# A change to a kernel

A Trainium2 kernel in Tile. Each change is traced through the code before it is run; then its result is given, and at the end why.

## The inputs

From the reference program:

~~~python
kernel_name = 'mk_adaln_d2_jaxref_r8_fb59f9'
~~~

The reference program's inputs, by name, type and shape:

~~~text
L0_attn_x: float32 [32, 256, 128]
L0_attn_w_dk: float32 [128, 128]
L0_attn_b_dk: float32 [128]
L0_attn_w_dv: float32 [128, 128]
L0_attn_b_dv: float32 [128]
L0_attn_w_uk: float32 [128, 128]
L0_attn_b_uk: float32 [128]
L0_attn_w_uv: float32 [128, 128]
L0_attn_b_uv: float32 [128]
L0_attn_w_o: float32 [128, 128]
L0_attn_b_o: float32 [128]
L0_ffn_gate_w: float32 [128, 8]
L0_ffn_w1: float32 [8, 128, 512]
L0_ffn_w2: float32 [8, 512, 128]
L0_ffn_w3: float32 [8, 128, 512]
L0_c: float32 [32, 128]
L0_wmod: float32 [128, 768]
L1_attn_in_proj_w: float32 [512, 128]
L1_attn_out_proj_w: float32 [128, 256]
L1_attn_conv_w_f: float32 [256, 4]
L1_attn_conv_b_f: float32 [256]
L1_attn_x_proj_w_f: float32 [40, 256]
L1_attn_dt_w_f: float32 [256, 8]
L1_attn_dt_b_f: float32 [256]
L1_attn_A_log_f: float32 [256, 16]
L1_attn_D_f: float32 [256]
L1_attn_conv_w_b: float32 [256, 4]
L1_attn_conv_b_b: float32 [256]
L1_attn_x_proj_w_b: float32 [40, 256]
L1_attn_dt_w_b: float32 [256, 8]
L1_attn_dt_b_b: float32 [256]
L1_attn_A_log_b: float32 [256, 16]
L1_attn_D_b: float32 [256]
L1_attn_ln1_g: float32 [128]
L1_attn_ln1_b: float32 [128]
L1_attn_ln_g: float32 [128]
L1_attn_ln_b: float32 [128]
L1_attn_kan_coef: float32 [2, 128, 128, 8]
L1_ffn_gate_w: float32 [128, 8]
L1_ffn_gate_b: float32 [8]
L1_ffn_w1: float32 [8, 128, 512]
L1_ffn_b1: float32 [8, 512]
L1_ffn_w2: float32 [8, 512, 128]
L1_ffn_b2: float32 [8, 128]
L1_c: float32 [32, 128]
L1_wmod: float32 [128, 768]
~~~

## The kernel

This version passes the check below. Parts that the changes do not touch are left out, as marked.

~~~python
import itertools
import math
from contextlib import ExitStack
import numpy as np
import concourse.bacc as bacc
import concourse.bass as bass
import concourse.tile as tile
from concourse import mybir
from concourse.bass_utils import run_bass_kernel_spmd
from concourse.masks import make_identity, make_upper_triangular
F32 = mybir.dt.float32
U32 = mybir.dt.uint32
AF = mybir.ActivationFunctionType
ALU = mybir.AluOpType
AX = mybir.AxisListType
PSUM = bass.MemoryType.PSUM
DRAM = bass.MemoryType.DRAM
P = 128
D = 128
T = 256
H = 16
DH = 8
HP = 32
E = 8
FF = 512
NF = FF // P
CAP = 80
# ... lines 28 to 34 stand in the diff
ROW = 2 * FF + NF * D
DI = 256
NB = DI // P
# ... lines 38 to 44 left out
MOD = 6 * D
SA, CA, GA, SB, CB, GB = range(6)
ROUND = 12582912.0
BIG = 1.0e30
MANUAL = {mybir.EngineType.PE, mybir.EngineType.Activation, mybir.EngineType.DVE, mybir.EngineType.Pool}
TURN = 6.283185
COLS = {}
for _name, _n in (
    ("b_dk", 1), ("b_dv", 1),
# ... lines 54 to 59 left out
def body(ctx: ExitStack, tc: tile.TileContext, a: dict, out: bass.AP):
    nc = tc.nc
    n_b = a["x"].shape[0]
    n_t = n_b * T // P
    n_p = n_b // 2
    def pool(stack, name, bufs=1, space=None):
        return stack.enter_context(tc.tile_pool(name=name, bufs=bufs, **({"space": space} if space else {})))
# ... lines 67 to 69 left out
    ident = const.tile([P, P], F32, tag="ident", name="ident")
    make_identity(nc, ident)
    mhalf = const.tile([P, 4], F32, tag="mhalf", name="mhalf")
# ... lines 73 to 77 left out
    def col(name, i=0, n=1):
        at = COLS[name][0] + i
        return cols[:, at : at + n]
    iota_e = const.tile([P, E], F32, tag="iota_e", name="iota_e")
    nc.gpsimd.iota(iota_e[:], pattern=[[1, E]], base=0, channel_multiplier=0, allow_small_or_imprecise_dtypes=True)
    xs = []
# ... lines 84 to 88 left out
    mods = []
    with ExitStack() as st:
        mp = pool(st, "modp", 2)
        mps = pool(st, "modps", 2, PSUM)
        for layer in range(2):
            wmod = mp.tile([P, MOD], F32, tag="wmod", name="wmod")
            nc.sync.dma_start(wmod[:], a[f"wmod{layer}"])
            cT = mp.tile([P, n_b], F32, tag="cT", name="cT")
            nc.sync.dma_start(cT[:], a[f"cT{layer}"])
            sc = mp.tile([P, n_b], F32, tag="sc", name="sc")
            nc.scalar.activation(sc[:], cT[:], AF.Silu)
            mod = mp.tile([n_b, MOD], F32, tag="mod", name="mod")
            for half in range(2):
                ps = mps.tile([n_b, MOD // 2], F32, tag="ps", name="ps")
                cut = slice(half * MOD // 2, (half + 1) * MOD // 2)
                nc.tensor.matmul(ps[:], sc[:], wmod[:, cut], start=True, stop=True)
                nc.vector.tensor_copy(mod[:, cut], ps[:])
            for which in (CA, CB):
                cut = mod[:, which * D : (which + 1) * D]
                nc.vector.tensor_scalar(cut, cut, 1.0, None, ALU.add)
            for which in (GA, GB):
                cut = mod[:, which * D : (which + 1) * D]
                sign = mp.tile([n_b, D], F32, tag="sign", name="sign")
                nc.vector.tensor_scalar(sign[:], cut, 0.0, 2.0, ALU.is_ge, ALU.mult)
                nc.vector.tensor_scalar(sign[:], sign[:], -1.0, None, ALU.add)
                size = mp.tile([n_b, D], F32, tag="size", name="size")
                nc.scalar.activation(size[:], cut, AF.Abs)
                nc.vector.tensor_scalar(size[:], size[:], 0.25, None, ALU.max)
                nc.vector.tensor_tensor(cut, sign[:], size[:], ALU.mult)
# ... lines 118 to 136 stand in the diff
    def tiles(t, n):
        return t.rearrange("p (b t) d -> p b t d", b=n)
    def transposed(ps, src, n):
        for t in range(n):
            nc.tensor.transpose(ps[:, t * P : (t + 1) * P], src[:, t, :], ident[:])
    names, named = itertools.count(), ""
    def over_e(v, n):
        return v.unsqueeze(2).to_broadcast([P, n, E])
    def restart(prefix):
        nonlocal names, named
        names, named = itertools.count(), prefix
    def wide(pl, n=n_t):
        k = f"{named}w{next(names)}"
        return pl.tile([P, n, E], F32, tag=k, name=k)
    def thin(pl, n=n_t):
        k = f"{named}t{next(names)}"
        return pl.tile([P, n], F32, tag=k, name=k)
    def first_max(pl, v, n=n_t):
        m = thin(pl, n)
        nc.vector.tensor_reduce(m[:], v[:], AX.X, ALU.max)
        eq = wide(pl, n)
        nc.vector.tensor_tensor(eq[:], v[:], over_e(m[:], n), ALU.is_equal)
        at = wide(pl, n)
        nc.vector.tensor_scalar(at[:], eq[:], -float(E), float(E), ALU.mult, ALU.add)
        nc.vector.tensor_tensor(at[:], at[:], iota_e[:].unsqueeze(1).to_broadcast([P, n, E]), ALU.add)
        first = thin(pl, n)
        nc.vector.tensor_reduce(first[:], at[:], AX.X, ALU.min)
        nc.vector.tensor_tensor(eq[:], at[:], over_e(first[:], n), ALU.is_equal)
        return m, eq
    upper = const.tile([P, P], F32, tag="upper", name="upper")
# ... lines 167 to 175 stand in the diff
        nc.vector.tensor_copy(tots[:], ps[:].rearrange("p (t e) -> p e t", e=E))
        cont = pl.tile([P, E, n], F32, tag=f"cont{k}", name=f"cont{k}")
        nc.gpsimd.memset(cont[:], 1.0)
        nc.gpsimd.memset(cont[:, :, 0:1], 0.0)
        so_far = pl.tile([P, E, n], F32, tag=f"sofar{k}", name=f"sofar{k}")
        nc.vector.tensor_tensor_scan(
            so_far[:].rearrange("p e t -> p (e t)"),
            cont[:].rearrange("p e t -> p (e t)"),
            tots[:].rearrange("p e t -> p (e t)"),
            0.0,
            ALU.mult,
# ... lines 187 to 193 stand in the diff
    n_blocks = 2 * n_tok // BR + E - 1
    layer0 = ctx.enter_context(ExitStack())
    rc = pool(layer0, "r_const")
    rh = pool(layer0, "r_h")
    rt = pool(layer0, "r_t")
    rs = pool(layer0, "r_s", 2)
    gate0 = rc.tile([P, E], F32, tag="gate0", name="gate0")
# ... lines 201 to 205 left out
    blank = rc.tile([P, FILL, WID], F32, tag="blank", name="blank")
    nc.gpsimd.memset(blank[:], 0.0)
    nc.gpsimd.memset(blank[:, :, D : D + 1], float(4 * n_tok))
    def blanked(part, parts):
        n = room // P // FILL // parts
        flat = rows_in[0:room, :].rearrange("(p a k) w -> p a (k w)", p=P, k=FILL)
        ins = nc.scalar.dma_start(
            flat[:, part * n : (part + 1) * n, :],
            blank[:].rearrange("p k w -> p (k w)").unsqueeze(1).to_broadcast([P, n, FILL * WID]),
        )
        blanks.append(ins.ins.name)
        if part == 0:
            nc.scalar.dma_start(rows_in[room:, :].rearrange("(p k) w -> p k w", k=2), blank[:, 0:2, :])
    ids = rc.tile([P, n_t], F32, tag="ids", name="ids")
    nc.gpsimd.iota(ids[:], pattern=[[P, n_t]], base=0, channel_multiplier=1, allow_small_or_imprecise_dtypes=True)
    ids2 = rc.tile([P, n_t], F32, tag="ids2", name="ids2")
    nc.gpsimd.tensor_scalar(ids2[:], ids[:], float(n_tok), None, ALU.add)
    filled = rc.tile([P, E], F32, tag="filled", name="filled")
    nc.gpsimd.iota(
        filled[:], pattern=[[n_tok, E]], base=-1, channel_multiplier=0, allow_small_or_imprecise_dtypes=True
    )
# ... lines 227 to 233 stand in the diff
        for b in blanks if group == "in" else ():
            tc.add_manual_dep(ins, b, sync, reason="blank rows first")
        groups[group].append(ins.name)
# ... lines 237 to 243 stand in the diff
        lg = rt.tile([P, n, E], F32, tag=k + "lg", name="lg")
        for i in range(n // 4):
            p = first // 2 + i
            mod = rs.tile([P, 2, 2 * D], F32, tag="mod", name="mod")
# ... lines 248 to 265 stand in the diff
                )
            nc.vector.tensor_copy(lg[:, 4 * i : 4 * i + 4, :].rearrange("p t e -> p (t e)"), ps[:, : 4 * E])
            yield
        restart(k)
        mag = wide(rt, n)
        nc.scalar.activation(mag[:], lg[:], AF.Abs)
        def multiplier(to, m, base):
            far = wide(rt, n)
            nc.vector.tensor_tensor(far[:], mag[:], over_e(m[:], n), ALU.max)
            diff = wide(rt, n)
            nc.vector.tensor_tensor(diff[:], lg[:], over_e(m[:], n), ALU.subtract)
            nc.vector.scalar_tensor_tensor(far[:], far[:], 0.02, diff[:], ALU.mult, ALU.add)
            nc.vector.tensor_scalar(far[:], far[:], 0.0, None, ALU.is_ge)
            ex = wide(rt, n)
            nc.vector.tensor_tensor(ex[:], base[:], over_e(m[:], n), ALU.subtract)
            nc.scalar.activation(ex[:], ex[:], AF.Exp)
            nc.vector.tensor_tensor(ex[:], ex[:], far[:], ALU.mult)
            tot = thin(rt, n)
            nc.vector.tensor_reduce(tot[:], ex[:], AX.X, ALU.add)
            nc.vector.reciprocal(to, tot[:])
        of_t = slice(2 * first, 2 * first + n)
        for to, of in zip(hs, (ids, ids2)):
            nc.gpsimd.tensor_copy(to[:, :, D], of[:, of_t])
        m1, hot1 = first_max(rt, lg, n)
        yield
        multiplier(hs[0][:, :, D + 1], m1, lg)
        yield
        rest = wide(rt, n)
        nc.vector.tensor_scalar(rest[:], hot1[:], -BIG, None, ALU.mult)
        nc.vector.tensor_tensor(rest[:], rest[:], lg[:], ALU.add)
        m2, hot2 = first_max(rt, rest, n)
        yield
        multiplier(hs[1][:, :, D + 1], m2, rest)
# ... lines 299 to 305 stand in the diff
        nc.vector.tensor_tensor(
            at[:], before[:].rearrange("p e t -> p t e"), within.rearrange("p (t e) -> p t e", e=E), ALU.add
        )
        rows_at = []
        for i, hot_i in enumerate((hot1, hot2)):
            nc.vector.tensor_tensor(hot_i[:], hot_i[:], at[:], ALU.mult)
            row = thin(rt, n)
            nc.vector.tensor_reduce(row[:], hot_i[:], AX.X, ALU.add)
            row_u = rt.tile([P, n], U32, tag=f"{k}row{i}", name=f"{k}row{i}")
            nc.vector.tensor_copy(row_u[:], row[:])
            rows_at.append(row_u)
        yield
        for t in range(n):
            for row_u, h in zip(rows_at, hs):
# ... lines 320 to 324 left out
                )
            yield
    with ExitStack() as st:
# ... lines 328 to 496 stand in the diff
                )
# ... lines 498 to 533 stand in the diff
        op = pool(st, "b_op", 4)
        ps_m = pool(st, "b_psm", 2, PSUM)
        ps_h = pool(st, "b_psh", 2, PSUM)
        ps_o = pool(st, "b_pso", 2, PSUM)
# ... lines 538 to 541 left out
            iota_k[:], pattern=[[1, n_blocks]], base=0, channel_multiplier=0, allow_small_or_imprecise_dtypes=True
        )
        empty = bc.tile([P, E], F32, tag="empty", name="empty")
# ... lines 545 to 551 stand in the diff
        nc.vector.tensor_tensor(blocks[:], filled[:], empty[:], ALU.subtract)
        nc.vector.tensor_scalar(blocks[:], blocks[:], 1.0 / BR, 0.5 - 0.5 / BR, ALU.mult, ALU.add)
        nc.vector.tensor_scalar(blocks[:], blocks[:], ROUND, None, ALU.add)
# ... lines 555 to 558 left out
        nc.vector.tensor_tensor(
            past[:],
            iota_k[:].unsqueeze(2).to_broadcast([P, n_blocks, E]),
            upto[:].unsqueeze(1).to_broadcast([P, n_blocks, E]),
            ALU.is_ge,
        )
        of = thin(bc, n_blocks)
        nc.vector.tensor_reduce(of[:], past[:], AX.X, ALU.add)
        nc.vector.tensor_tensor(past[:], past[:], blocks[:].unsqueeze(1).to_broadcast([P, n_blocks, E]), ALU.mult)
        at = thin(bc, n_blocks)
        nc.vector.tensor_reduce(at[:], past[:], AX.X, ALU.add)
        nc.vector.tensor_tensor(at[:], iota_k[:], at[:], ALU.subtract)
        nc.vector.tensor_scalar(at[:], at[:], float(P), None, ALU.mult)
        nc.vector.scalar_tensor_tensor(at[:], of[:], float(n_tok // 2), at[:], ALU.mult, ALU.add)
        nc.vector.tensor_scalar(at[:], at[:], float(room // 2), iota_p[:], ALU.min, ALU.add)
# ... lines 574 to 587 left out
        for j in range(n_blocks):
# ... lines 589 to 610 left out
            hT = bp.tile([P, BR], F32, tag="hT", name="hT")
# ... lines 612 to 625 left out
            for t in range(2):
                for c in range(NF):
                    f = 2 * FF + c * D
                    nc.tensor.matmul(
# ... lines 630 to 634 left out
                        skip_group_check=True,
# ... lines 636 to 656 left out
    rt = pool(ctx, "d_rt")
    def choose(c, bank):
# ... lines 659 to 675 left out
        _, hot = first_max(rt, pr, n)
        flat_hot = hot[:].rearrange("p t e -> p (t e)")
        yield
        ps = bank()
# ... lines 680 to 696 left out
        before = rt.tile([P, n, E], F32, tag="before", name="before")
        nc.vector.tensor_tensor(before[:].rearrange("p t e -> p e t"), upto[:], tots[:], ALU.subtract)
        yield
        ps = bank()
        nc.tensor.matmul(ps[:, :P], flat_hot, upper[:], start=True, stop=False, skip_group_check=True)
        nc.tensor.matmul(
# ... lines 703 to 707 left out
            skip_group_check=True,
# ... lines 709 to 715 left out
    with ExitStack() as st:
        wc = pool(st, "wc")
        sp = pool(st, "c_sp", 2)
# ... lines 719 to 722 left out
        ps_y = pool(st, "c_psy", 1, PSUM)
        ps_m = pool(st, "c_psm", 1, PSUM)
        y_bank = ps_y.tile([P, 2, T], F32, tag="y", name="y")
        m_bank = ps_m.tile([P, 2, T], F32, tag="m", name="m")
        turns = iter(range(10**6))
# ... lines 728 to 765 left out
        for i in range(2 * NB):
# ... lines 767 to 772 left out
            nc.vector.tensor_scalar(skip[:, i, :], ident[:], col("D", i), None, ALU.mult)
        das = []
        for d in range(2):
            das.append([wc.tile([P, 2, 2, T], F32, tag=f"da{d}{i}", name=f"da{d}{i}") for i in range(3)])
# ... lines 777 to 783 left out
        nc.vector.tensor_scalar(turn[:, 0:1], col("ln_g"), 1.0 / (2 * math.pi), None, ALU.mult)
        nc.vector.tensor_scalar(turn[:, 1:2], col("ln_b"), 1.0 / (2 * math.pi), None, ALU.mult)
# ... lines 786 to 788 left out
        def half_bank():
            return m_bank[:, next(turns) % 2, :]
        def vector_of(mod, i):
# ... lines 792 to 817 stand in the diff
            of_two = sp.tile([P, 2, 2, D], F32, tag="of_two", name="of_two", bufs=1)
            for i in range(2):
                of_i = rows_out[i * n_tok + b * T : i * n_tok + (b + 1) * T, :]
                reads("out", nc.sync.dma_start(of_two[:, i], of_i.rearrange("(t p) d -> p t d", p=P)))
            gb = sp.tile([P, D], F32, tag="gb0", name="gb0", bufs=1)
            nc.sync.dma_start(gb[:], mods[0][b, GB * D : (GB + 1) * D].partition_broadcast(P))
            mod = sp.tile([P, 2 * D], F32, tag="mod_a", name="mod_a", bufs=1)
            nc.sync.dma_start(mod[:], mods[1][b, 0 : 2 * D].partition_broadcast(P))
            yield
            nc.gpsimd.tensor_tensor(of_two[:, 0], of_two[:, 0], of_two[:, 1], ALU.add)
            nc.gpsimd.tensor_tensor(of_two[:, 0], of_two[:, 0], vector_of(gb, 0), ALU.mult)
            yield
# ... lines 830 to 841 stand in the diff
            nc.scalar.activation(oT[:], ps[:], AF.Identity, scale=col("ln1_g"), bias=col("ln1_b"))
            yield
            sz = sp.tile([P, NB, T], F32, tag="sz", name="sz", bufs=3)
            for n in range(NB):
                ps = half_bank()
                at = DI + n * P
                nc.tensor.matmul(ps[:], in_w[:, at : at + P], oT[:], start=True, stop=True)
                nc.scalar.copy(sz[:, n, :], ps[:])
            yield
            xc = sp.tile([P, 2, NB, T], F32, tag="xc", name="xc")
            for d in range(2):
                for n in range(NB):
                    ps = half_bank()
                    for c in range(DC - 1, -1, -1):
                        s = DC - 1 - c
                        to = ps[:, s:T] if d == 0 else ps[:, 0 : T - s]
                        of = oT[:, 0 : T - s] if d == 0 else oT[:, s:T]
                        nc.tensor.matmul(
                            to, taps[:, d, n, c, :], of, start=(s == 0), stop=(c == 0), skip_group_check=True
                        )
                    nc.scalar.activation(xc[:, d, n, :], ps[:], AF.Identity, bias=col("conv_b", d * NB + n))
# ... lines 863 to 867 left out
            for d in range(2):
                for i in range(2):
                    ps = half_bank()
                    for n in range(NB):
                        nc.tensor.matmul(
# ... lines 873 to 877 left out
                            skip_group_check=True,
# ... lines 879 to 882 left out
            for d in range(2):
                ps = half_bank()
                for n in range(NB):
                    nc.tensor.matmul(
# ... lines 887 to 891 left out
                        skip_group_check=True,
# ... lines 893 to 910 left out
            ready[b] = h, sz, xc, dt, u, bc
        FRONT = 25
        def back(b, h, ys):
            x = row_of(b)
            mod = sp.tile([P, 4 * D], F32, tag="mod_b", name="mod_b")
            nc.sync.dma_start(mod[:], mods[1][b, GA * D : (GB + 1) * D].partition_broadcast(P))
            ps = half_bank()
            for t in range(2):
                for i in range(2 * NB):
                    nc.tensor.matmul(
# ... lines 921 to 925 left out
                        skip_group_check=True,
                    )
# ... lines 928 to 934 stand in the diff
            nc.scalar.activation(w[:], ps[:], AF.Identity, scale=turn[:, 0:1], bias=turn[:, 1:2])
            yield
# ... lines 937 to 939 left out
            for cut in halves:
# ... lines 941 to 943 left out
                nc.scalar.activation(m[:, cut], r[:, cut], AF.Identity, bias=rounds[:, 0:1])
                nc.scalar.activation(m[:, cut], m[:, cut], AF.Identity, bias=rounds[:, 1:2])
                yield
                nc.gpsimd.tensor_tensor(r[:, cut], r[:, cut], m[:, cut], ALU.subtract)
# ... lines 948 to 950 left out
            for cut in halves:
                nc.scalar.activation(r[:, cut], r[:, cut], AF.Sin, scale=TURN)
                nc.scalar.activation(m[:, cut], m[:, cut], AF.Sin, scale=-TURN, bias=halfpi[:])
            yield
            for k in range(0, GRID, 2):
                ps = half_bank()
                for t in range(2):
                    for i in (k, k + 1):
                        for j, of in enumerate((m, r)):
                            nc.tensor.matmul(
                                ps[:, t * D : (t + 1) * D],
                                of[:, i, t * P : (t + 1) * P],
# ... lines 963 to 965 left out
                                skip_group_check=True,
# ... lines 967 to 969 left out
            nc.gpsimd.tensor_tensor(h[:], h[:], vector_of(mod, 0), ALU.mult)
            nc.gpsimd.tensor_tensor(x, x, h[:], ALU.add)
            to = slice(b * T, (b + 1) * T)
            fin = fin_d[to, :].rearrange("(t p) w -> p t w", p=P)
            ins = nc.sync.dma_start(out_rows[to, :].rearrange("(t p) d -> p t d", p=P), x)
            stored.append(ins.ins.name)
            nc.sync.dma_start(fin[:, :, FIN_X : FIN_X + D], x)
# ... lines 977 to 983 stand in the diff
            yield
            ps = half_bank()
            transposed(ps, h2, 2)
            h2T = one.tile([P, T], F32, tag="h2T", name="h2T")
            nc.scalar.copy(h2T[:], ps[:])
            yield
            ps = half_bank()
# ... lines 991 to 994 left out
            at = 2 * b % (2 * LAST)
            nc.vector.tensor_copy(lg[:, at : at + 2, :].rearrange("p t e -> p (t e)"), ps[:, : 2 * E])
            done = 2 * (b + 1)
            if done % LAST == 0 and done < n_t:
                yield
                yield from choose(done // LAST - 1, half_bank)
        UNITS = 2 * NB * 2 * 2
        PER_Y = UNITS // (2 * NB)
        n_u = n_b * UNITS
        class Unit:
            def __init__(self, k):
# ... lines 1006 to 1008 left out
                qs, rows = divmod(i % PER_Y, 2)
# ... lines 1010 to 1017 left out
        def spread_out(k_a, k_u):
            work = []
# ... lines 1020 to 1027 left out
            for i in range(4):
                for of in work:
                    to, lhs, rhs = of[i]
# ... lines 1031 to 1044 left out
        def scanned(k):
            e = live[k]
            step = 1 if e.d == 0 else -1
            e.hs = big.tile([P, 4, T], F32, tag="hs", name="hs")
# ... lines 1049 to 1060 left out
        def gathered(k):
            pair = [live.pop(k), live.pop(k + 1)]
            e = pair[0]
            y = sums[k // PER_Y] = y_bank[:, k // PER_Y % 2, :]
            if k % PER_Y == 0:
                nc.tensor.matmul(
# ... lines 1067 to 1071 left out
                    skip_group_check=True,
                )
            for i in range(4):
                for of in pair:
                    j, r, p, q = of.groups[i]
                    nc.tensor.matmul(
# ... lines 1078 to 1082 left out
                        skip_group_check=True,
                    )
        gated = {}
        streams = []
        def gate_y(i):
            b, at = divmod(i, 2 * NB)
# ... lines 1089 to 1094 left out
        with tc.manual_schedule(engines=MANUAL):
# ... lines 1096 to 1116 left out
    with ExitStack() as st:
        wd = pool(st, "wd")
        sp = pool(st, "d_sp", 4)
        ps_m = pool(st, "d_psm", 3, PSUM)
# ... lines 1121 to 1132 left out
        def a_bank():
            return ps_m.tile([P, 512], F32, tag="m", name="m")
        for _ in choose(n_t // LAST - 1, a_bank):
# ... lines 1136 to 1140 left out
        at = wd.tile([P, E], F32, tag="at", name="at")
# ... lines 1142 to 1157 left out
        for half in range(4):
# ... lines 1159 to 1174 left out
        for e in range(E):
            of = fin[:CAP, e, :]
# ... lines 1177 to 1204 left out
            for name in stored:
                tc.add_manual_dep(ins, name, sync, reason="behind the residual's rows")
def laid_out(v):
# ... lines 1208 to 1223 left out
    inv = (np.float32(1.0) / np.float32(10000.0) ** (np.arange(0, DH, 2, dtype=np.float32) / np.float32(DH))).astype(
# ... lines 1225 to 1297 left out
~~~

## The check

Each version is built for the chip and then run in the instruction-level simulator with its race detector on. The run must end, and the outputs must be finite and agree with the reference within bounds. A version can fail by a data race, a semaphore race, a deadlock, NaN or inf, wrong values, a read of memory that it has not written, or a refusal by the build. The simulator fills memory that was never written with NaN and refuses most reads of bytes that still belong to an earlier tile. Tile gives a tile its slot at its first write; tiles of one tag take their slots in the order in which the code first writes them, while other ready work may be reordered; a deadlock over slots is found when the kernel is built.

## Change 1, to the kernel above

~~~diff
--- before.py
+++ after.py
@@ -28,7 +28,7 @@
 LAST = 16
 FIN_X, FIN_G, FIN_S = D, 2 * D, 3 * D
 FIN = 3 * D + 1
-CHUNKS = 7 * (4,) + (2, 2)
+CHUNKS = 6 * (4,) + 4 * (2,)
 BR = 2 * P
 WID = D + 2
 WBUF = 3
@@ -118,19 +118,6 @@
             mod_d = scratch.tile([n_b, MOD], F32, tag=f"mod{layer}", name=f"mod{layer}")
             nc.sync.dma_start(mod_d[:], mod[:])
             mods.append(mod_d)
-    def norm(sp, to, src, eps, n=4):
-        st6 = sp.tile([P, n, 6], F32, tag="st6", name="st6")
-        mv = sp.tile([P, n, 2], F32, tag="mv", name="mv")
-        for t in range(n):
-            nc.vector.bn_stats(st6[:, t, :], src[:, t, :])
-            nc.vector.bn_aggr(mv[:, t, :], st6[:, t, :])
-        rstd = sp.tile([P, n], F32, tag="rstd", name="rstd")
-        nc.vector.tensor_scalar(rstd[:], mv[:, :, 1], eps, None, ALU.add)
-        nc.gpsimd.tensor_tensor(rstd[:], rstd[:], mhalf[:, :n], ALU.pow)
-        for t in range(n):
-            nc.vector.tensor_scalar(
-                to[:, t, :], src[:, t, :], mv[:, t, 0:1], rstd[:, t : t + 1], ALU.subtract, ALU.mult
-            )
     def per_row(mod, which, n):
         v = mod[:, :, which * D : (which + 1) * D]
         return v.unsqueeze(2).to_broadcast([P, n, 2, D])
@@ -167,9 +154,9 @@
     make_upper_triangular(nc, upper[:])
     ones = const.tile([P, P], F32, tag="ones", name="ones")
     nc.gpsimd.memset(ones[:], 1.0)
-    def running(pl, ps_m, hot, n):
+    def running(pl, bank, hot, n):
         flat_hot = hot[:].rearrange("p t e -> p (t e)")
-        ps = ps_m.tile([P, 512], F32, tag="m", name="m")[:, : n * E]
+        ps = bank()[:, : n * E]
         nc.tensor.matmul(ps[:], ones[:], flat_hot, start=True, stop=True)
         k = f"{named}{next(names)}"
         tots = pl.tile([P, E, n], F32, tag=f"tots{k}", name=f"tots{k}")
@@ -187,7 +174,7 @@
             ALU.add,
         )
         nc.vector.tensor_tensor(tots[:], so_far[:], tots[:], ALU.subtract)
-        ps = ps_m.tile([P, 512], F32, tag="m", name="m")[:, : n * E]
+        ps = bank()[:, : n * E]
         nc.tensor.matmul(ps[:], upper[:], flat_hot, start=True, stop=True)
         return tots, so_far, ps
     n_tok = n_b * T
@@ -227,7 +214,9 @@
     groups = {"in": [], "out": []}
     sync = mybir.DependencyInfo(mybir.DependencyClass.Sync, mybir.DependencyReason.DATA)
     blanks = []
+    spacer = rc.tile([P, 1], F32, tag="spacer", name="spacer")
     def scattered(group, **args):
+        nc.gpsimd.memset(spacer[:], 0.0)
         ins = nc.gpsimd.indirect_dma_start(in_offset=None, **args).ins
         tc.declare_no_dep(ins, group=group, reason="rows of their own")
         tc.add_to_no_dep_group(group, ins)
@@ -237,7 +226,28 @@
     def reads(group, ins):
         for name in groups[group]:
             tc.add_manual_dep(ins.ins, name, sync, reason="scattered rows")
-    def routed(first, n_rows, ps_m):
+    def normed(sp, to, src, eps, n=2):
+        st6 = sp.tile([P, n, 6], F32, tag=f"st6_{n}", name="st6", bufs=3)
+        mv = sp.tile([P, n, 2], F32, tag=f"mv_{n}", name="mv", bufs=3)
+        for t in range(n):
+            nc.vector.bn_stats(st6[:, t, :], src[:, t, :])
+        for t in range(n):
+            nc.vector.bn_aggr(mv[:, t, :], st6[:, t, :])
+        yield
+        rstd = sp.tile([P, n], F32, tag=f"rstd_{n}", name="rstd", bufs=3)
+        off = sp.tile([P, n], F32, tag=f"off_{n}", name="off", bufs=3)
+        nc.gpsimd.tensor_scalar(rstd[:], mv[:, :, 1], eps, None, ALU.add)
+        nc.gpsimd.tensor_tensor(rstd[:], rstd[:], mhalf[:, :n], ALU.pow)
+        nc.gpsimd.tensor_tensor(off[:], mv[:, :, 0], rstd[:], ALU.mult)
+        nc.gpsimd.tensor_scalar(off[:], off[:], -1.0, None, ALU.mult)
+        yield
+        for t in range(n):
+            nc.scalar.activation(
+                to[:, t, :], src[:, t, :], AF.Identity, scale=rstd[:, t : t + 1], bias=off[:, t : t + 1]
+            )
+            if t % 2 == 1:
+                yield
+    def routed(first, n_rows, bank):
         n = 2 * n_rows
         k = f"{n}_"
         hs = [rh.tile([P, n, WID], F32, tag=f"h{i}_{n}", name=f"h{i}_{n}") for i in range(2)]
@@ -248,18 +258,18 @@
             for j in range(2):
                 nc.sync.dma_start(mod[:, j, :], mods[0][2 * p + j, SB * D : (CB + 1) * D].partition_broadcast(P))
             h = hs[0][:, 4 * i : 4 * i + 4, 0:D]
-            norm(rs, h, xs[p], 1e-5)
-            yield
+            yield from normed(rs, h, xs[p], 1e-5, 4)
             nc.gpsimd.tensor_tensor(tiles(h, 2), tiles(h, 2), per_row(mod, CB - SB, 2), ALU.mult)
             nc.gpsimd.tensor_tensor(tiles(h, 2), tiles(h, 2), per_row(mod, 0, 2), ALU.add)
             yield
-            ps = ps_m.tile([P, 512], F32, tag="m", name="m")
-            transposed(ps, h, 4)
             hT = rs.tile([P, 512], F32, tag="hT", name="hT")
-            nc.scalar.copy(hT[:], ps[:])
-            nc.scalar.copy(hs[1][:, 4 * i : 4 * i + 4, 0:D], h)
-            yield
-            ps = ps_m.tile([P, 512], F32, tag="m", name="m")
+            for j in range(2):
+                ps = bank()
+                transposed(ps, h[:, 2 * j : 2 * j + 2, :], 2)
+                nc.scalar.copy(hT[:, j * T : (j + 1) * T], ps)
+                nc.scalar.copy(hs[1][:, 4 * i + 2 * j : 4 * i + 2 * j + 2, 0:D], h[:, 2 * j : 2 * j + 2, :])
+                yield
+            ps = bank()
             for t in range(4):
                 nc.tensor.matmul(
                     ps[:, t * E : (t + 1) * E], hT[:, t * P : (t + 1) * P], gate0[:], start=True, stop=True
@@ -299,7 +309,7 @@
         yield
         hot = wide(rt, n)
         nc.vector.tensor_tensor(hot[:], hot1[:], hot2[:], ALU.add)
-        before, so_far, within = running(rt, ps_m, hot, n)
+        before, so_far, within = running(rt, bank, hot, n)
         nc.vector.tensor_tensor(before[:], before[:], filled[:].unsqueeze(2).to_broadcast([P, E, n]), ALU.add)
         nc.vector.tensor_tensor(filled[:], filled[:], so_far[:, :, n - 1], ALU.add)
         at = wide(rt, n)
@@ -328,169 +338,194 @@
         wa = pool(st, "wa")
         pads = pool(st, "pads")
         sp = pool(st, "a_sp", 2)
-        ap1 = pool(st, "a_1", 1)
-        pp = pool(st, "a_p", 3)
-        ps_s = pool(st, "a_pss", 3, PSUM)
-        ps_m = pool(st, "a_psm", 2, PSUM)
-        wdk, wdv, wuk, wuv, wo = (wa.tile([P, D], F32, tag=n, name=n) for n in ("wdk", "wdv", "wuk", "wuv", "wo"))
-        for t, n in ((wdk, "w_dk"), (wdv, "w_dv"), (wuk, "w_uk"), (wuv, "w_uv"), (wo, "w_o")):
+        ps_e = pool(st, "a_pse", 1, PSUM)
+        ps_x = pool(st, "a_psx", 2, PSUM)
+        ps_y = pool(st, "a_psy", 1, PSUM)
+        ps_m = pool(st, "a_psm", 1, PSUM)
+        o_bank = ps_y.tile([P, 2, T], F32, tag="o", name="o")
+        m_bank = ps_m.tile([P, 2, T], F32, tag="m", name="m")
+        turns = itertools.count()
+        def half_bank():
+            return m_bank[:, next(turns) % 2, :]
+        wuk, wuv, wo = (wa.tile([P, D], F32, tag=n, name=n) for n in ("wuk", "wuv", "wo"))
+        downs = [wa.tile([P, D], F32, tag=n, name=n) for n in ("wdk", "wdv")]
+        for t, n in (*zip(downs, ("w_dk", "w_dv")), (wuk, "w_uk"), (wuv, "w_uv"), (wo, "w_o")):
             nc.sync.dma_start(t[:], a[n])
         rows = wa.tile([P, 3, D], F32, tag="rows", name="rows")
         nc.sync.dma_start(rows[:].rearrange("p a d -> p (a d)"), a["rows"].partition_broadcast(P))
-        cosT = wa.tile([P, 4, DH], F32, tag="cosT", name="cosT")
-        sinT = wa.tile([P, 4, DH], F32, tag="sinT", name="sinT")
-        nc.sync.dma_start(cosT[:], a["cos"])
-        nc.sync.dma_start(sinT[:], a["sin"])
-        padded = []
-        for i in range(2):
-            three = [pads.tile([P, 4, H, HP], F32, tag=f"{n}{i}", name=f"{n}{i}") for n in ("q", "k", "v")]
-            for t in three:
+        cosT = wa.tile([P, 2, DH], F32, tag="cosT", name="cosT")
+        sinT = wa.tile([P, 2, DH], F32, tag="sinT", name="sinT")
+        nc.sync.dma_start(cosT[:], a["cos"][:, 0:2])
+        nc.sync.dma_start(sinT[:], a["sin"][:, 0:2])
+        w_kv = wa.tile([P, 2, D], F32, tag="w_kv", name="w_kv")
+        for i, (down, up, bias) in enumerate(((downs[0], wuk, "b_dk"), (downs[1], wuv, "b_dv"))):
+            ps = half_bank()
+            nc.tensor.transpose(ps[:, :P], down[:], ident[:])
+            downT = wa.tile([P, P], F32, tag=f"downT{i}", name=f"downT{i}")
+            nc.vector.tensor_copy(downT[:], ps[:, :P])
+            ps = half_bank()
+            nc.tensor.matmul(ps[:, :D], downT[:], up[:], start=True, stop=True)
+            nc.vector.tensor_copy(w_kv[:, i, :], ps[:, :D])
+            ps = half_bank()
+            nc.tensor.matmul(ps[:, :D], col(bias).to_broadcast([P, P]), up[:], start=True, stop=True)
+            nc.vector.tensor_tensor(rows[:, i, :], rows[:, i, :], ps[:, :D], ALU.add)
+        padded = {}
+        for n, bufs in (("q", 4), ("k", 2), ("v", 4)):
+            padded[n] = [pads.tile([P, 2, H, HP], F32, tag=f"{n}{i}", name=f"{n}{i}") for i in range(bufs)]
+            for t in padded[n]:
                 nc.gpsimd.memset(t[:], 0.0)
-            for t in three[1:]:
-                nc.gpsimd.memset(t[:, :, :, DH : DH + 1], 1.0)
-            padded.append(three)
-        cosB = cosT[:].unsqueeze(2).to_broadcast([P, 4, H, DH])
+                if n != "q":
+                    nc.gpsimd.memset(t[:, :, :, DH : DH + 1], 1.0)
+        def pad(n, b):
+            return padded[n][b % len(padded[n])]
+        cosB = cosT[:].unsqueeze(2).to_broadcast([P, 2, H, DH])
         half = DH // 2
         def rope(to, src):
-            turned = ap1.tile([P, 4, H, DH], F32, tag="turned", name="turned")
+            turned = sp.tile([P, 2, H, DH], F32, tag="turned", name="turned")
             nc.gpsimd.tensor_tensor(to[:, :, :, 0:DH], src, cosB, ALU.mult)
             for lo, of in ((0, half), (half, 0)):
                 nc.gpsimd.tensor_tensor(
                     turned[:, :, :, lo : lo + half],
                     src[:, :, :, of : of + half],
-                    sinT[:, :, lo : lo + half].unsqueeze(2).to_broadcast([P, 4, H, half]),
+                    sinT[:, :, lo : lo + half].unsqueeze(2).to_broadcast([P, 2, H, half]),
                     ALU.mult,
                 )
             nc.gpsimd.tensor_tensor(to[:, :, :, 0:DH], to[:, :, :, 0:DH], turned[:], ALU.add)
-        def heads_transposed(to, pad, bb):
-            ps = ps_s.tile([P, 2, 2 * T], F32, tag="s", name="s")
+        def row_of(b):
+            return xs[b // 2][:, 2 * (b % 2) : 2 * (b % 2) + 2, :]
+        mod_of, kTs, qTs, qmTs = {}, {}, {}, {}
+        def prepared(b):
+            q_pad, k_pad, v_pad = (pad(n, b) for n in "qkv")
+            mod = mod_of[b] = sp.tile([P, 3 * D], F32, tag="mod", name="mod", bufs=5)
+            nc.sync.dma_start(mod[:], mods[0][b, 0 : 3 * D].partition_broadcast(P))
+            h = sp.tile([P, 2, D], F32, tag="h", name="h", bufs=3)
+            yield from normed(sp, h, row_of(b), 1e-5)
+            ca, sa = (mod[:, i * D : (i + 1) * D].unsqueeze(1).to_broadcast([P, 2, D]) for i in (CA, SA))
+            nc.gpsimd.tensor_tensor(h[:], h[:], ca, ALU.mult)
+            nc.gpsimd.tensor_tensor(h[:], h[:], sa, ALU.add)
+            nc.gpsimd.memset(q_pad[:, :, :, DH : DH + 1], 0.0)
+            yield
+            rope(q_pad, h[:].rearrange("p t (h d) -> p t h d", d=DH))
+            ps = half_bank()
+            transposed(ps, h, 2)
+            hT = sp.tile([P, T], F32, tag="hT", name="hT")
+            nc.scalar.copy(hT[:], ps)
+            yield
+            kk = sp.tile([P, 2, D], F32, tag="kk", name="kk")
+            for t in range(2):
+                ps = half_bank()
+                nc.tensor.matmul(
+                    ps,
+                    hT[:, t * P : (t + 1) * P],
+                    w_kv[:].rearrange("p i d -> p (i d)"),
+                    start=True,
+                    stop=True,
+                )
+                nc.vector.tensor_tensor(kk[:, t, :], ps[:, 0:D], rows[:, 0, :], ALU.add)
+                nc.vector.tensor_tensor(
+                    v_pad[:, t, :, 0:DH],
+                    ps[:, D:].rearrange("p (h d) -> p h d", d=DH),
+                    rows[:, 1, :].rearrange("p (h d) -> p h d", d=DH),
+                    ALU.add,
+                )
+                yield
+            rope(k_pad, kk[:].rearrange("p t (h d) -> p t h d", d=DH))
+        PREPARED = 8
+        def heads_transposed(to, of, g):
+            ps = half_bank()
+            for t in range(2):
+                src = of[:, t, 4 * g : 4 * g + 4, :]
+                nc.tensor.transpose(ps[:, t * P : (t + 1) * P], src.rearrange("p h d -> p (h d)"), ident[:])
+            nc.scalar.copy(to[:, g, :], ps)
+        def turned(b):
+            kT = kTs[b] = sp.tile([P, 4, T], F32, tag="kT", name="kT", bufs=3)
+            qT = qTs[b] = sp.tile([P, 4, T], F32, tag="qT", name="qT")
             for g in range(4):
-                for t in range(2):
-                    src = pad[:, 2 * bb + t, 4 * g : 4 * g + 4, :]
-                    at = (g % 2) * T + t * P
-                    nc.tensor.transpose(ps[:, g // 2, at : at + P], src.rearrange("p h d -> p (h d)"), ident[:])
-            nc.scalar.copy(to[:].rearrange("p g t -> p (g t)"), ps[:].rearrange("p i t -> p (i t)"))
-        def prepared(p):
-            q_pad, k_pad, v_pad = padded[p % 2]
-            mod = sp.tile([P, 2, 3 * D], F32, tag="mod", name="mod")
-            for i in range(2):
-                nc.sync.dma_start(mod[:, i, :], mods[0][2 * p + i, 0 : 3 * D].partition_broadcast(P))
-            h = sp.tile([P, 4, D], F32, tag="h", name="h")
-            norm(sp, h, xs[p], 1e-5)
-            nc.gpsimd.tensor_tensor(tiles(h, 2), tiles(h, 2), per_row(mod, CA, 2), ALU.mult)
-            nc.gpsimd.tensor_tensor(tiles(h, 2), tiles(h, 2), per_row(mod, SA, 2), ALU.add)
-            yield
-            ps = ps_m.tile([P, 512], F32, tag="m", name="m")
-            transposed(ps, h, 4)
-            hT = sp.tile([P, 512], F32, tag="hT", name="hT")
-            nc.scalar.copy(hT[:], ps[:])
-            nc.gpsimd.memset(q_pad[:, :, :, DH : DH + 1], 0.0)
-            rope(q_pad, h[:].rearrange("p t (h d) -> p t h d", d=DH))
-            yield
-            for wd, wu, bias, row, which in ((wdk, wuk, "b_dk", 0, "k"), (wdv, wuv, "b_dv", 1, "v")):
-                ps = ps_m.tile([P, 512], F32, tag="m", name="m")
-                nc.tensor.matmul(ps[:], wd[:], hT[:], start=True, stop=True)
-                cT = sp.tile([P, 512], F32, tag="ckvT", name="ckvT")
-                nc.scalar.activation(cT[:], ps[:], AF.Identity, bias=col(bias))
+                heads_transposed(kT, pad("k", b), g)
                 yield
-                ps = ps_m.tile([P, 512], F32, tag="m", name="m")
-                for t in range(4):
-                    nc.tensor.matmul(
-                        ps[:, t * D : (t + 1) * D], cT[:, t * P : (t + 1) * P], wu[:], start=True, stop=True
-                    )
-                up = ps[:].rearrange("p (t d) -> p t d", t=4)
-                over = rows[:, row, :].unsqueeze(1).to_broadcast([P, 4, D])
-                if which == "k":
-                    kk = ap1.tile([P, 4, D], F32, tag="kk", name="kk")
-                    nc.vector.tensor_tensor(kk[:], up, over, ALU.add)
-                    rope(k_pad, kk[:].rearrange("p t (h d) -> p t h d", d=DH))
-                else:
-                    nc.vector.tensor_tensor(
-                        v_pad[:, :, :, 0:DH],
-                        up.rearrange("p t (h d) -> p t h d", d=DH),
-                        over.rearrange("p t (h d) -> p t h d", d=DH),
-                        ALU.add,
-                    )
+                heads_transposed(qT, pad("q", b), g)
                 yield
-            ready[2 * p] = ready[2 * p + 1] = mod
-        def unit(jp, g, keys, queries):
-            sc = ps_s.tile([P, 2, 2, T], F32, tag="s", name="s")
+        UNITS_A = 8
+        n_s = n_b * UNITS_A
+        exs = {}
+        def unit(to, k, stationary, moving):
+            g, jp = divmod(k % UNITS_A, 2)
             for t in range(2):
                 for i in range(2):
                     r = slice(HP * (2 * jp + i), HP * (2 * jp + i + 1))
+                    yield to[:, i, t, :], stationary[r, g, t * P : (t + 1) * P], moving[r, g, :]
+        def scores(k_e, k_m):
+            work = []
+            if 0 <= k_e < n_s:
+                b = k_e // UNITS_A
+                e = exs[k_e] = ps_e.tile([P, 2, 2, T], F32, tag="e", name="e")
+                work.append(unit(e, k_e, kTs[b], qmTs[b]))
+            found = None
+            if 0 <= k_m < n_s:
+                b = k_m // UNITS_A
+                found = ps_x.tile([P, 2, 2, T], F32, tag="x", name="x")
+                work.append(unit(found, k_m, qTs[b], kTs[b]))
+            for pair in zip(*work):
+                for to, lhs, rhs in pair:
+                    nc.tensor.matmul(to, lhs, rhs, start=True, stop=True)
+            if 0 <= k_e < n_s:
+                ex = sp.tile([P, 2, 2, T], F32, tag="ex", name="ex", bufs=4)
+                nc.scalar.activation(ex[:], exs[k_e][:], AF.Exp, scale=1.0 / math.sqrt(DH))
+                exs[k_e] = ex
+            if found is not None:
+                b, i = divmod(k_m, UNITS_A)
+                nc.vector.tensor_reduce(
+                    pad("q", b)[:, :, 2 * i : 2 * i + 2, DH].rearrange("p t h -> p h t"),
+                    found[:],
+                    AX.X,
+                    ALU.max,
+                    negate=True,
+                )
+        oTs = {}
+        def weighted(k):
+            b, i = divmod(k, UNITS_A)
+            g = i // 2
+            if g == 0:
+                oTs[b] = sp.tile([P, 4, T], F32, tag="oT", name="oT")
+            pair = exs.pop(k), exs.pop(k + 1)
+            o = o_bank[:, k // 2 % 2, :]
+            for t in range(2):
+                for j in range(4):
                     nc.tensor.matmul(
-                        sc[:, i, t, :], keys[r, g, t * P : (t + 1) * P], queries[r, g, :], start=True, stop=True
+                        o[HP * j : HP * (j + 1), :],
+                        pad("v", b)[:, t, 4 * g + j, :],
+                        pair[j // 2][:, j % 2, t, :],
+                        start=(t == 0),
+                        stop=(t == 1),
+                        skip_group_check=True,
                     )
-            return sc
-        def maxima(b):
-            bb = b % 2
-            q_pad, k_pad, _ = padded[b // 2 % 2]
-            kT = sp.tile([P, 4, T], F32, tag="kT", name="kT")
-            heads_transposed(kT, k_pad, bb)
-            qT = sp.tile([P, 4, T], F32, tag="qT", name="qT")
-            heads_transposed(qT, q_pad, bb)
-            yield
-            for g in range(4):
-                for jp in range(2):
-                    sc = unit(jp, g, qT, kT)
-                    at = 4 * g + 2 * jp
-                    nc.vector.tensor_reduce(
-                        q_pad[:, 2 * bb : 2 * bb + 2, at : at + 2, DH].rearrange("p t h -> p h t"),
-                        sc[:],
-                        AX.X,
-                        ALU.max,
-                        negate=True,
+            nc.scalar.copy(oTs[b][:, g, :], o)
+        def finished(b):
+            oT = oTs.pop(b)
+            ao = sp.tile([P, 2, D], F32, tag="ao", name="ao")
+            for t in range(2):
+                for gg in range(2):
+                    ps = half_bank()
+                    for g in range(2):
+                        nc.tensor.transpose(
+                            ps[:, g * P : (g + 1) * P], oT[:, 2 * gg + g, t * P : (t + 1) * P], ident[:]
+                        )
+                    by_head = ps.rearrange("p (h d) -> p h d", d=HP)
+                    inv = sp.tile([P, H // 2], F32, tag="inv", name="inv")
+                    nc.vector.reciprocal(inv[:], by_head[:, :, DH])
+                    nc.vector.tensor_tensor(
+                        ao[:, t, gg * D // 2 : (gg + 1) * D // 2].rearrange("p (h d) -> p h d", d=DH),
+                        by_head[:, :, 0:DH],
+                        inv[:].unsqueeze(2).to_broadcast([P, H // 2, DH]),
+                        ALU.mult,
                     )
                     yield
-            qmT = sp.tile([P, 4, T], F32, tag="qmT", name="qmT")
-            heads_transposed(qmT, q_pad, bb)
-            scored[b] = kT, qmT
-            yield
-        def attended(b):
-            p, bb = divmod(b, 2)
-            kT, qmT = scored.pop(b)
-            v_pad = padded[p % 2][2]
-            x = xs[p][:, 2 * bb : 2 * bb + 2, :]
-            oT = sp.tile([P, 4, T], F32, tag="oT", name="oT")
-            for g in range(4):
-                exs = []
-                for jp in range(2):
-                    sc = unit(jp, g, kT, qmT)
-                    ex = pp.tile([P, 2, 2, T], F32, tag="ex", name="ex")
-                    nc.scalar.activation(ex[:], sc[:], AF.Exp, scale=1.0 / math.sqrt(DH))
-                    exs.append(ex)
-                    yield
-                av = ps_m.tile([P, 512], F32, tag="m", name="m")
-                for t in range(2):
-                    for j in range(4):
-                        nc.tensor.matmul(
-                            av[HP * j : HP * (j + 1), 0:T],
-                            v_pad[:, 2 * bb + t, 4 * g + j, :],
-                            exs[j // 2][:, j % 2, t, :],
-                            start=(t == 0),
-                            stop=(t == 1),
-                        )
-                nc.scalar.copy(oT[:, g, :], av[:, 0:T])
-            ao = sp.tile([P, 2, D], F32, tag="ao", name="ao")
-            for t in range(2):
-                ps = ps_m.tile([P, 512], F32, tag="m", name="m")
-                for g in range(4):
-                    nc.tensor.transpose(ps[:, g * P : (g + 1) * P], oT[:, g, t * P : (t + 1) * P], ident[:])
-                by_head = ps[:].rearrange("p (h d) -> p h d", d=HP)
-                inv = sp.tile([P, H], F32, tag="inv", name="inv")
-                nc.vector.reciprocal(inv[:], by_head[:, :, DH])
-                nc.vector.tensor_tensor(
-                    ao[:, t, :].rearrange("p (h d) -> p h d", d=DH),
-                    by_head[:, :, 0:DH],
-                    inv[:].unsqueeze(2).to_broadcast([P, H, DH]),
-                    ALU.mult,
-                )
-            yield
-            ps = ps_m.tile([P, 512], F32, tag="m", name="m")
+            ps = half_bank()
             transposed(ps, ao, 2)
             aoT = sp.tile([P, T], F32, tag="aoT", name="aoT")
-            nc.scalar.copy(aoT[:], ps[:, :T])
-            ps = ps_m.tile([P, 512], F32, tag="m", name="m")
+            nc.scalar.copy(aoT[:], ps)
+            yield
+            ps = half_bank()
             for t in range(2):
                 nc.tensor.matmul(
                     ps[:, t * D : (t + 1) * D], aoT[:, t * P : (t + 1) * P], wo[:], start=True, stop=True
@@ -498,36 +533,46 @@
             y = sp.tile([P, 2, D], F32, tag="y", name="y")
             nc.vector.tensor_tensor(
                 y[:],
-                ps[:, : 2 * D].rearrange("p (t d) -> p t d", t=2),
+                ps.rearrange("p (t d) -> p t d", t=2),
                 rows[:, 2, :].unsqueeze(1).to_broadcast([P, 2, D]),
                 ALU.add,
             )
-            ga = ready[b][:, bb, GA * D : (GA + 1) * D].unsqueeze(1).to_broadcast([P, 2, D])
+            yield
+            ga = mod_of.pop(b)[:, GA * D : (GA + 1) * D].unsqueeze(1).to_broadcast([P, 2, D])
             nc.gpsimd.tensor_tensor(y[:], y[:], ga, ALU.mult)
+            x = row_of(b)
             nc.gpsimd.tensor_tensor(x, x, y[:], ALU.add)
-        ready, scored = {}, {}
-        behind = []
-        def together(*work):
-            work = [w for w in work if w is not None]
-            while work:
-                work = [w for w in work if next(w, work) is not work]
+        starts = list(itertools.accumulate(CHUNKS, initial=0))
+        streams, behind = [], []
+        with tc.manual_schedule(engines=MANUAL):
+            for s in range(-2 * UNITS_A - PREPARED, n_s + 9 * UNITS_A):
+                b, i = divmod(s, UNITS_A)
+                scores(s + 1, s + UNITS_A)
+                if s % 2 == 1 and 0 <= s - 1 < n_s:
+                    weighted(s - 1)
+                m = s + UNITS_A - 2
+                if s % 2 == 0 and 0 <= m < n_s:
+                    b_m, g = m // UNITS_A, m % UNITS_A // 2
+                    if g == 0:
+                        qmTs[b_m] = sp.tile([P, 4, T], F32, tag="qmT", name="qmT")
+                    heads_transposed(qmTs[b_m], pad("q", b_m), g)
+                b_p, i_p = divmod(s + 2 * UNITS_A + PREPARED, UNITS_A)
+                if i_p == 0 and b_p < n_b:
+                    streams.append(prepared(b_p))
+                if i == 0 and 0 <= b + 2 < n_b:
+                    streams.append(turned(b + 2))
+                if i == 1 and 0 <= b - 1 < n_b:
+                    streams.append(finished(b - 1))
+                if i == 2 and b - 2 in range(4):
+                    blanked(b - 2, 4)
+                if i == 2 and b - 1 in starts[1:-1]:
+                    c = starts.index(b - 1) - 1
+                    behind.append(routed(starts[c], CHUNKS[c], half_bank))
+                streams[:] = [w for w in streams if next(w, w) is not w]
                 if behind and next(behind[0], behind) is behind:
                     behind.pop(0)
-        together(prepared(0))
-        ahead = None
-        together(maxima(0))
-        starts = list(itertools.accumulate(CHUNKS, initial=0))
-        for b in range(n_b):
-            if b in starts[1:]:
-                behind.append(routed(b - CHUNKS[starts.index(b) - 1], CHUNKS[starts.index(b) - 1], ps_m))
-            if b in range(1, 5):
-                blanked(b - 1, 4)
-            p, bb = divmod(b, 2)
-            if bb == 0:
-                ahead = prepared(p + 1) if p + 1 < n_p else None
-            together(attended(b), maxima(b + 1) if b + 1 < n_b else None, ahead if bb == 0 else None)
-        while behind:
-            together(behind.pop(0))
+                if s > n_s + UNITS_A + 1 and not streams and not behind:
+                    break
     with ExitStack() as st:
         bc = pool(st, "b_c")
         bp = pool(st, "b_bp", 3)
@@ -545,7 +590,7 @@
         nc.gpsimd.iota(
             empty[:], pattern=[[n_tok, E]], base=-1, channel_multiplier=0, allow_small_or_imprecise_dtypes=True
         )
-        for _ in routed(starts[-2], CHUNKS[-1], ps_m):
+        for _ in routed(starts[-2], CHUNKS[-1], lambda: ps_m.tile([P, 512], F32, tag="m", name="m")[:, :T]):
             pass
         restart("k")
         blocks = thin(bc, E)
@@ -792,26 +837,6 @@
             return mod[:, i * D : (i + 1) * D].unsqueeze(1).to_broadcast([P, 2, D])
         def row_of(b):
             return xs[b // 2][:, 2 * (b % 2) : 2 * (b % 2) + 2, :]
-        def normed(to, src, eps):
-            st6 = sp.tile([P, 2, 6], F32, tag="st6", name="st6", bufs=3)
-            mv = sp.tile([P, 2, 2], F32, tag="mv", name="mv", bufs=4)
-            for t in range(2):
-                nc.vector.bn_stats(st6[:, t, :], src[:, t, :])
-            for t in range(2):
-                nc.vector.bn_aggr(mv[:, t, :], st6[:, t, :])
-            yield
-            rstd = sp.tile([P, 2], F32, tag="rstd", name="rstd", bufs=4)
-            off = sp.tile([P, 2], F32, tag="off", name="off", bufs=4)
-            nc.gpsimd.tensor_scalar(rstd[:], mv[:, :, 1], eps, None, ALU.add)
-            nc.gpsimd.tensor_tensor(rstd[:], rstd[:], mhalf[:, :2], ALU.pow)
-            nc.gpsimd.tensor_tensor(off[:], mv[:, :, 0], rstd[:], ALU.mult)
-            nc.gpsimd.tensor_scalar(off[:], off[:], -1.0, None, ALU.mult)
-            yield
-            for t in range(2):
-                nc.scalar.activation(
-                    to[:, t, :], src[:, t, :], AF.Identity, scale=rstd[:, t : t + 1], bias=off[:, t : t + 1]
-                )
-            yield
         ready = {}
         def front(b):
             x = row_of(b)
@@ -830,12 +855,12 @@
             nc.gpsimd.tensor_tensor(x, x, of_two[:, 0], ALU.add)
             yield
             h = sp.tile([P, 2, D], F32, tag="h", name="h", bufs=4)
-            yield from normed(h, x, 1e-5)
+            yield from normed(sp, h, x, 1e-5)
             nc.gpsimd.tensor_tensor(h[:], h[:], vector_of(mod, CA), ALU.mult)
             nc.gpsimd.tensor_tensor(h[:], h[:], vector_of(mod, SA), ALU.add)
             yield
             o = one.tile([P, 2, D], F32, tag="o", name="o")
-            yield from normed(o, h, 1e-12)
+            yield from normed(sp, o, h, 1e-12)
             ps = half_bank()
             transposed(ps, o, 2)
             oT = one.tile([P, T], F32, tag="oT", name="oT")
@@ -928,7 +953,7 @@
             om = one.tile([P, 2, D], F32, tag="om", name="om")
             nc.scalar.copy(om[:].rearrange("p t d -> p (t d)"), ps[:])
             yield
-            yield from normed(om, om, 1e-12)
+            yield from normed(sp, om, om, 1e-12)
             ps = half_bank()
             transposed(ps, om, 2)
             w = one.tile([P, T], F32, tag="w", name="w")
@@ -977,7 +1002,7 @@
             nc.sync.dma_start(fin[:, :, FIN_G : FIN_G + D], vector_of(mod, GB - GA))
             yield
             h2 = one.tile([P, 2, D], F32, tag="h2", name="h2")
-            yield from normed(h2, x, 1e-5)
+            yield from normed(sp, h2, x, 1e-5)
             nc.gpsimd.tensor_tensor(h2[:], h2[:], vector_of(mod, CB - GA), ALU.mult)
             nc.gpsimd.tensor_tensor(h2[:], h2[:], vector_of(mod, SB - GA), ALU.add)
             nc.sync.dma_start(fin[:, :, 0:D], h2[:])
~~~

### Trace

1. Hunks in order.
- `CHUNKS`: six chunks of 4 rows, four of 2; sum 32, so `n_b` = 32, `n_s` = 256.
- `norm` removed; `normed` moved up, tags `st6_n`, `mv_n`, `rstd_n`, `off_n`, 3 slots.
- `running` and `routed` take `bank()`; PSUM views of 256 columns.
- `scattered`: a GpSimd memset of `spacer` before each indirect DMA.
- Attention rewritten: PSUM pools `a_pse`, `a_psx`, `a_psy`, `a_psm`; folded `w_kv`; pads q×4, k×2, v×4; generators inside `tc.manual_schedule`.
- Last `routed` gets a lambda bank; layer-1 callers use the shared `normed`.

2. PSUM space. `e` [P,2,2,256] fp32 is 4 KiB, 2 banks; `x` 2×2 banks; `o` 1; `m` 1. Total 8 of 8, provided no PSUM pool stands in the left-out lines; the old version also used 3×2+2 = 8. In `unit`, `to[:, i]` is bank i and the row group is 2jp+i. `e` and `found` are separate tiles, so within one `scores` call different row tiles get different banks.

3. The `m_bank` ring is shared by all generators. Can a half be overwritten before its read is issued? Each `half_bank()` use issues its reader before the next `yield`: both transposes in `routed`, `lg`, `kk`/`v_pad`, `heads_transposed`, `finished`. In `running`, the first half is read by the `tots` copy; `within` is read by the `at` add with no yield between. n·E = 64 columns fit. Every matmul there has `start=True`.

4. `weighted`: `o` is half k//2 % 2 of one bank, with four quadrant groups. By the Trainium skill, "PSUM — Partial Sum Buffer", a first matmul clears bits per bank and quadrant, not data. Each call finishes t=0 and t=1 before the next call opens, so no group loses its bits.

5. Folding. Old: kk = (h·wd + b)·wu + row. New: `downT`ᵀ·up = wd·wu. `col(bias).to_broadcast([P, P])` as lhsT gives Σ_k b[k]·up[k,n] on every partition, added to `rows[:, i]`. The algebra holds up to fp32 rounding. The stationary operand now has column step 0. The Trainium skill, "TensorE: Matmul & The Clock Gate", gives a step range including 0 only for non-fp32 fast loads. For fp32 the Trainium skill does not say, so a refusal stays possible. `cos[:, 0:2]` assumes the four tiles repeat per row; the host lines are left out.

6. `prepared(b)` steps. The loop starts at s=−24 and `prepared(b)` starts at S=8b−24, advancing the same step. S: stats; S+1: rstd; S+2: activations; S+3: modulation and memset; S+4: q rope and `hT`; S+5, S+6: `kk`, `v_pad`; S+7 = 8b−17: k rope. `turned(b)` starts at 8b−16, one step later, so `PREPARED = 8` matches.

7. `turned(b)` writes kT group g at 8b−16+2g and qT group g at 8b−15+2g, last at 8b−9. Max scores with k_m = s+8 read them over s=8b−8..8b−1. `qmT` group g is built at s=8b−6+2g. It needs units 2g and 2g+1, reduced at 8b−8+2g and 8b−7+2g, both earlier. Exp unit 8b+u runs at 8b+u−1 and needs g=u//2. For u=0 that is 8b−1 against −6; for u=6 it is 8b+5 against 8b. `qmTs[0]` exists at −6, before s=−1.

8. Pad rings.
- k, 2 deep: last read 8b−10; rewritten by b+2 at 8b−1.
- q, 4 deep: last read 8b; b+4 memsets at 8b+11.
- v, 4 deep: written 8b−19; `weighted(8b+6)` reads at 8b+7; b+4 writes at 8b+13.
Column DH of q is zero for `qT` and −max for `qmT`, as before.

9. Tag slots under fixed engine order.
- `kT` (3): live 8b−16..8b+6; b+3 writes at 8b+8.
- `qT` (2): last read 8b−1; b+2 writes at 8b+1.
- `qmT` (2): last read 8b+6; next at 8b+10.
- `oT` (2): finished by 8b+12; b+2 first writes at 8b+17.
- `mod` (5): `finished(b)` starts at 8b+9 and reads `ga` at 8b+15; b+5 loads at 8b+16.
- `ex` (4): at odd s, tiles s−1, s and s+1 are live.
- `e` (1): the Exp frees it in the same `scores` call.
Every release precedes the reuse in program order. The name `turned` inside `rope` is a local and does not clash.

10. SP queue. SP is not in `MANUAL`. The load of `mod` b+5 waits for `ga` of row b, which needs no later SP work. The `rs` `mod` loads, 2 slots, wait on earlier routed work. Could one of them block an attention load issued earlier in program order? That depends on scheduler ordering, which is not printed; it remains a small risk.

11. `routed` timing. Starts are 0,4,…,24,26,28,30,32. A chunk ending at row b−1 is appended at s=8b+2. Its last row b−2 has `x` updated at 8(b−2)+15 = 8b−1, before the read. Chunk 0 starts at 42; `blanked` runs at 18, 26, 34, 42 and precedes it, so `blanks` holds four names before any scatter. `blanked` issues on the scalar queue and depends only on `blank`.

12. Does the loop finish `behind`? Steps for n=8: two trips of 4+1+2+1 = 8, then 5 routing yields plus possibly one in the hunk context, 1, 8 scatters and the closing call: about 31 to 32. Chunks arrive every 32 steps, so they barely queue. Chunk 5 starts at 202 and ends near 234. For n=4: 8+6+1+4+1, about 20. Chunks 6, 7, 8 arrive at 218, 234, 250 and end near 254, 274, 294. The range ends at 256+72 = 328. The break needs s>265 with both lists empty; `finished(31)` starts at 257 and ends at 263. `starts[-2]` = 30 runs afterwards on rows 30 and 31. All 32 rows are routed in order, which keeps `filled` consistent.

13. `normed` with 3 slots. In attention only `prepared` uses the `_2` tags, one call per 8 steps; `routed` uses `rs`. In layer 1, `mv`, `rstd` and `off` fall from 4 slots to 3. `mv` lives two steps, stats to `off`; `rstd` and `off` live two steps. A cycle needs four calls overlapping within that window. The stream driver is left out. The yield count stays 3 for n=2, so `FRONT = 25` holds. For n=4, `mhalf[:, :4]` fits.

14. `spacer` is only written, GpSimd after GpSimd, and Tile tracks it. `finished` takes heads 8gg..8gg+7 into `ao` columns 64gg..64gg+63, with the denominator at column DH. The DVE operations there have at most one PSUM input. SBUF: pads stay 10×4 KiB against 6×8 KiB; `kT`, `ex` and the others grow little.

15. Weighing. No certain fault follows from the printed lines. The possible ones, by order met: a build refusal of the step-0 stationary operand, then a slot deadlock from the 3-slot `normed` tags or SP ordering. The tightest new access is the `mod` ring, closed by `bufs=5` with one step to spare, and the k rope, closed by `PREPARED = 8`. The forecast is a pass.

Verdict before the run: it passes the check (chance of passing: 66 in 100).

### Result

The version passed the check.

## Why change 1 passed

A near version produced NaN or inf:

~~~text
NonfiniteError: rows_out_200 has 16384 nan elements, 50%
~~~

From that version to this one:

~~~diff
--- before.py
+++ after.py
@@ -29,5 +29,5 @@
 FIN_X, FIN_G, FIN_S = D, 2 * D, 3 * D
 FIN = 3 * D + 1
-CHUNKS = 7 * (4,) + (2, 2)
+CHUNKS = 6 * (4,) + 4 * (2,)
 BR = 2 * P
 WID = D + 2
@@ -546,5 +546,5 @@
         streams, behind = [], []
         with tc.manual_schedule(engines=MANUAL):
-            for s in range(-2 * UNITS_A - PREPARED, n_s + 3 * UNITS_A):
+            for s in range(-2 * UNITS_A - PREPARED, n_s + 9 * UNITS_A):
                 b, i = divmod(s, UNITS_A)
                 scores(s + 1, s + UNITS_A)
~~~

The easiest place to break is the tail of the step loop. `routed` is a generator, advanced once per step by `next(behind[0], behind)`, and no printed line drains `behind` after the loop. The rule comes from the code: the range must outlast the last queued chunk. An n=8 chunk takes 16+5+8+1 = 30 calls, an n=4 chunk 8+5+4+1 = 18.

Near version: the range ends at s=279. Rows 24 to 27 run over s=234 to 263. Rows 28 and 29 start at 264 and get 16 calls: 13 before the scatters, then t=0, 1, 2. The t=3 scatters, the second tile of row 29, are never traced. The message agrees: 128 tokens × 128 = 16384 elements, half of one 256×128 read of `rows_out` into `of_two`. Likely those rows stayed unwritten; the lines that write `rows_out` are left out.

This version: chunks run 202 to 231, 232 to 249, 250 to 267 and 268 to 285. `n_s + 9 * UNITS_A` allows steps up to 327, and the break waits for `not streams and not behind`. The bound is the fix. The new `CHUNKS` alone would end later, at 285 against 281, and lose all four tiles under the old bound (not run).

On a chip. No chip run of this version is shown, and a pass in the simulator leaves that open.

The trace in hindsight. Step 12 decided it, with wrong counts. "about 31 to 32" is 30: five yields precede the scatters, the hunk's included. "about 20" is 18. "ends near 234" is 231, and "254, 274, 294" are 249, 267, 285, still inside 328. Step 11: "A chunk ending at row b−1" is false; it ends at row b−2, as the step then used. The pass settles, for build and simulator only, the step-0 stationary operand (step 5), SP ordering (step 10) and the 3-slot tags (step 13). Steps 2, 5 and 13 rested on left-out lines; step 10 rested on scheduler ordering.

To carry over. When generators are advanced once per step of a bounded loop and the drain after it is removed, count the yields of each queued generator and check that the last one finishes before the range ends; a truncated generator drops its instructions silently.
